# A change to a kernel

A Trainium2 kernel in raw Bass. Each change is traced through the code before it is run; then its result is given, and at the end why.

## The inputs

From the reference program:

~~~python
kernel_name = 'mk_metaformer_d2_conv_nchw256_r4_e4d76e'
~~~

The reference program's inputs, by name, type and shape:

~~~text
x: float32 [8, 64, 24, 24]
L0_conv_w11: float32 [32, 64]
L0_conv_g1: float32 [32]
L0_conv_b1: float32 [32]
L0_conv_m1: float32 [32]
L0_conv_v1: float32 [32]
L0_conv_w12: float32 [64, 496]
L0_conv_g2: float32 [64]
L0_conv_b2: float32 [64]
L0_conv_m2: float32 [64]
L0_conv_v2: float32 [64]
L0_conv_wfc: float32 [64, 128]
L0_conv_bfc: float32 [64]
L0_ffn_Wr: float32 [64, 8]
L0_ffn_br: float32 [8]
L0_ffn_W1: float32 [8, 64, 128]
L0_ffn_b1: float32 [8, 128]
L0_ffn_W2: float32 [8, 128, 64]
L0_ffn_b2: float32 [8, 64]
L0_ffn_gamma: float32 [64]
L0_ffn_beta: float32 [64]
L1_conv_w: float32 [64, 64, 3, 3]
L1_ffn_Wg: float32 [64, 8]
L1_ffn_bg: float32 [8]
L1_ffn_W1: float32 [8, 64, 256]
L1_ffn_b1: float32 [8, 256]
L1_ffn_W2: float32 [8, 256, 64]
L1_ffn_b2: float32 [8, 64]
~~~

## The kernel

This version passes the check below. Parts that the changes do not touch are left out, as marked.

~~~python
from contextlib import ExitStack
import numpy as np
import concourse.bass as bass
from concourse import mybir
BATCH, CH, HT, WD = 8, 64, 24, 24
PIX = HT * WD
MID = 32
EXP = 8
F0 = 128
F1 = 256
HID = F1 // 128
PAIRS = BATCH // 2
COLS = PAIRS * PIX
BANK = 384
TILE = 128
NT = COLS // TILE
NCH = COLS // BANK
CT = BANK // TILE
GROUPS = 2
GCH = NCH // GROUPS
GCOLS = COLS // GROUPS
GTILES = NT // GROUPS
GN = 2 * GTILES
PIECES = 4
PIECE = BANK // PIECES
HALFPIX = PIX // 2
ROWS = HT // 2
GT = 4
# ... lines 29 to 41 left out
AX = mybir.AxisListType.X
EARLY = {
    "center": 128, "piece_mean": 4 * 32, "bn1": 4, "bn2": 4, "bfc": 1, "piece_rows": 4 * 128, "w11": 128,
# ... lines 45 to 51 stand in the diff
    "conv": TAPS * CH, "wg": 2 * EXP, "bg": EXP, "order": EXP, "b1": UNITS, "b2": EXP,
    "w1": EXP * F1, "w2": UNITS * CH,
}
def places(table):
    out, at = {}, 0
# ... lines 57 to 70 left out
def images_in(c):
    return c * BANK // PIX
def pieces(c):
    out, a = [], c * BANK
    while a < (c + 1) * BANK:
        p, y0 = a // PIX, a % PIX // WD
        ny = min(HT - y0, ((c + 1) * BANK - a) // WD)
# ... lines 78 to 85 stand in the diff
STEPS = len(SPANS) * TEAMS * BLOCKS
RING = 2
HELD = 4
# ... lines 89 to 97 stand in the diff
SLOTS = 8
GROUP_BANK = [0, 6]
CONV_PAIR = [1, 2, 1, 2, 3, 3, 3, 3]
LOGIT_BANK = [3, 6]
TURN_BANK = [[4, 5, 4], [7, 6, 7]]
def batch_of(i, c):
    return next(b for b, cs in enumerate(BATCHES[i]) if c in cs)
# ... lines 105 to 108 left out
def ln_bank(i, c):
    return LN_BANK[i][c] if i < 2 else GROUP_BANK[c // GCH] + (c % GCH + i) % 2
# ... lines 111 to 118 left out
ROOT1_AT, SPREAD1_AT, SUM1_AT = 16.5, 18.5, 21
# ... lines 120 to 125 left out
def first_stages():
    out = []
    for c in range(NCH):
# ... lines 129 to 139 stand in the diff
    return [("constants",), ("unread", 11)] + RAMP + [step for _, step in sorted(out, key=lambda o: o[0])] + [("router",), ("route_logits",), ("route_loads",), ("route_picks",)]
def first_mixture(pairs):
# ... lines 142 to 171 left out
    at = NORM_AT
# ... lines 173 to 179 left out
    at = GATE_AT
# ... lines 181 to 186 left out
    at = [(q, g, b) for q in range(len(SPANS)) for g in range(TEAMS) for b in range(BLOCKS)]
    out = [(n / 2, ("hidden", *at[n])) for n in range(STEPS)] + [(n / 2 + 0.74, ("down", *at[n])) for n in range(STEPS)]
    return sorted(out, key=lambda o: o[0])
# ... lines 190 to 218 left out
def build(nc, x, early_in, mix0_in, late_in, gates_hbm, out):
# ... lines 220 to 223 left out
    with ctx:
        def sb(name, shape, dt=F32):
            return ctx.enter_context(nc.sbuf_tensor(name, shape, dt))
        def sem(name):
            return ctx.enter_context(nc.semaphore(name))
# ... lines 229 to 231 left out
        def E(name, rows=128):
            return early[0:rows, at_e[name][0]:at_e[name][1]]
        def M(name, rows=128):
            return mix0[0:rows, at_m[name][0]:at_m[name][1]]
        def L(name, rows=128):
            return late[0:rows, at_l[name][0]:at_l[name][1]]
        conv_hl = sb("conv_hl", [128, TAPS, 2, CH], F32R)
        X = sb("X", [128, COLS])
        D = sb("D", [128, COLS])
        Q = sb("Q", [128, COLS])
# ... lines 242 to 251 stand in the diff
        amp = sb("amp", [128, NCH, 2, BANK])
        amp_flat = amp[:, :, :, :].rearrange("p c h n -> p (c h n)")
        moved = sb("moved", [128, SLOTS, 2, BANK])
        rl1 = sb("rl1", [32 * PIECES, PIECE])
        rl1sq = sb("rl1sq", [32 * PIECES, 2, PIECE])
        h1 = sb("h1", [128, 4, PIX])
        gram = h1[:, :, 0:BANK]
        yraw = sb("yraw", [128, COLS])
        w1sel = sb("w1sel", [128, PAIRS, 2, F0])
# ... lines 261 to 268 stand in the diff
        pickd = sb("pickd", [8, 2, BATCH, 2])
        pickb = sb("pickb", [128, BATCH * 2])
        picki = sb("picki", [1, BATCH * 2], I32)
# ... lines 272 to 275 left out
        w2sel = sb("w2sel", [128, BATCH, 2, CH])
        w2b1sel = sb("w2b1sel", [128, 4 * PAIRS, CH + 1])
        img = sb("img", [128, BATCH, PADN], F32R)
# ... lines 279 to 285 stand in the diff
        PS = ctx.enter_context(nc.psum_tensor("PS", [128, 8, 512], F32))
        def pair(k, n=BANK, lo=0, hi=128):
            return PS[lo:hi, 2 * k:2 * k + 2, 0:n]
# ... lines 289 to 292 left out
        def icols(t, p, lo=0, hi=128):
            return t[lo:hi, p * PIX:(p + 1) * PIX].rearrange("p (j n) -> p j n", j=2)
        def two(t):
# ... lines 296 to 302 stand in the diff
        root = sem("root")
        LN = [{k: sem(f"ln{i}_{k}") for k in
               ("centered", "squared", "copied", "summed", "rooted", "inverted", "spread", "normed", "high", "low")}
# ... lines 306 to 316 stand in the diff
        x2_done = sem("x2_done")
        img0 = sem("img0")
        conv_w = sem("conv_w")
        conv_mm, conv_low, conv_a, x3_done = sem("conv_mm"), sem("conv_low"), sem("conv_a"), sem("x3_done")
        lg_mm, gt, gt_act = sem("lg_mm"), sem("gt"), sem("gt_act")
        gT_mm, gT_done = sem("gT_mm"), sem("gT_done")
        gates_out = [sem(f"gates_out{g}") for g in range(GROUPS)]
# ... lines 324 to 326 left out
        stored = sem("stored")
        def down_bank(m):
            return 6 if m >= BOTH_FROM and m % 2 else 4
        def hid(n, half):
            return h2[n // 2 % 2][:, 2 * (n % 2) + half, :]
# ... lines 332 to 345 stand in the diff
            ov = out.rearrange("(h p) c y z -> h c p (y z)", h=2)
            sp.dma_start(early[:, 0:at_e["piece_rows"][0]], early_in[:, 0:at_e["piece_rows"][0]]).then_inc(first_ld, 16)
            for p in range(PAIRS):
                sp.dma_start(X[0:64, p * PIX:(p + 1) * PIX], xv[p, 0]).then_inc(x_in[p], 16)
                if p == 1:
                    sp.dma_start(early[:, at_e["piece_rows"][0]:at_e["l1_sum"][0]], early_in[:, at_e["piece_rows"][0]:at_e["l1_sum"][0]]).then_inc(rows_ld, 16)
# ... lines 352 to 364 stand in the diff
                    for half in range(2):
                        src = gates_hbm[EXP * half + e0:EXP * half + e1, a:a + n].unsqueeze(0).to_broadcast([64, e1 - e0, n])
                        sp.dma_start(gB[q % 2][64 * half:64 * half + 64, e0:e1, 0:n], src).then_inc(gB_in[q][k], 16)
            def store(q):
                a, n = SPANS[q]
                sp.wait_ge(o_add, EXP * (q + 1))
                count = 0
# ... lines 372 to 384 left out
            for q in range(len(SPANS)):
                if q + 2 < len(SPANS):
                    sp.wait_ge(o_mul, EXP * (q + 1))
                    gates_over_channels(q + 2)
                sent += store(q)
# ... lines 390 to 395 stand in the diff
                    for p in range(images_for(c)):
                        pe.wait_ge(x_in[p], 32)
                    if same_bank(0, c) is not None:
                        pe.wait_ge(LN[0]["normed"], same_bank(0, c) + 1)
# ... lines 400 to 409 left out
                else:
# ... lines 411 to 420 left out
                    if k < 2 and i > 2:
                        pe.wait_ge(LN[i - 1]["normed"], GCH * g + k + 2)
                    if k == 2:
                        pe.wait_ge(LN[i]["squared"], c - 1)
                        pe.wait_ge(LN[i]["copied"], c - 1)
# ... lines 426 to 434 stand in the diff
                pe.wait_ge(LN[i]["squared"], cs[-1] + 1)
                for c in cs:
                    if ln_bank(i, c) == bank:
                        pe.wait_ge(LN[i]["copied"], c + 1)
                mean = E("piece_mean").rearrange("p (k m) -> p k m", k=PIECES)
                for k in range(PIECES):
                    for j, c in enumerate(cs):
                        a = c * BANK + k * PIECE
                        mm = pe.matmul(PS[32 * j:32 * j + 32, bank, BANK:BANK + PIECE], mean[:, k], Q[:, a:a + PIECE],
# ... lines 444 to 469 left out
            def amplify(c):
# ... lines 471 to 478 left out
            def l1(c):
                pe.wait_ge(early_ld, 16)
                pe.wait_ge(amp_done, 2 * c + 2)
                w = E("l1_sum").rearrange("p (k m) -> p k m", k=PIECES)
                for half in range(2):
                    for k in range(PIECES):
# ... lines 485 to 490 stand in the diff
                    pe.wait_ge(LN[0]["normed"], 4)
                elif t == 0 and c > 1:
                    pe.wait_ge(y_copied, c - 1)
                w = E("w12").rearrange("p (t o) -> p t o", t=GT)[:, t]
                for half in range(2):
# ... lines 496 to 501 stand in the diff
                    pe.wait_ge(LN[0]["normed"], (3, 5)[c])
                else:
                    pe.wait_ge(x1_done, c - 1)
                sel = E("half_rows").rearrange("p (k m) -> p k m", k=PIECES)
                for k in range(PIECES):
                    mm = pe.matmul(PS[:, FC_BANK[c % 2], k * PIECE:(k + 1) * PIECE], sel[:, k], rl1sq[:, c % 2, :], start=True, stop=True,
                                   skip_group_check=True)
                mm.then_inc(l1_bc, 1)
            def fc(c):
                pe.wait_ge(y_act, c + 1)
                pe.matmul(psum(FC_BANK[c % 2]), E("wfcx"), N[:, chunk(c)], start=True, stop=False)
                pe.matmul(psum(FC_BANK[c % 2]), E("wfcy"), yraw[:, chunk(c)], start=False, stop=True).then_inc(fc_mm, 1)
# ... lines 514 to 520 stand in the diff
            def route_picks():
                pe.wait_ge(rt, RT_PICKED)
                pe.matmul(PS[:, 4, 16:32], M("ones8", 8), pickd[:, 0, :, :].rearrange("p b c -> p (b c)"),
                          start=True, stop=True).then_inc(rt_pe, 1)
            def weights():
# ... lines 526 to 528 left out
                pe.matmul(PS[0:8, 5, 0:8], r8[:, 14, :], M("eye8", 8), start=True, stop=True,
                          skip_group_check=True).then_inc(rt_pe, 1)
            def bias():
                pe.wait_ge(rt, RT_WDT)
                for half in range(2):
                    mm = pe.matmul(PS[64 * half:64 * half + 64, 5, 16:16 + PAIRS], M("b2", 8), wdT[:, PAIRS * half:PAIRS * half + PAIRS],
                                   start=True, stop=True, skip_group_check=True)
                mm.then_inc(rt_pe, 1)
            def hidden0(n):
# ... lines 538 to 548 left out
                for j in range(2):
                    a = p * PIX + j * HALFPIX
                    for half in range(2):
                        q = slice(64 * half, 64 * half + 64)
                        mm = pe.matmul(PS[:, 2 * hidden0_pair(n + half) + j, 0:HALFPIX], w1sel[q, p, k, :], N[q, a:a + HALFPIX],
# ... lines 554 to 559 stand in the diff
                if k == 0:
                    if p == 0:
                        pe.wait_ge(rt, RT_B2)
                    else:
                        pe.wait_ge(f0_res, p)
                for j in range(2):
                    for half in range(2):
                        mm = pe.matmul(PS[64 * half:64 * half + 64, 4 + j, 0:HALFPIX], w2sel[:, PAIRS * half + p, k, :],
# ... lines 568 to 573 stand in the diff
                pe.wait_ge(conv_w, 2)
                pe.wait_ge(LN[3]["high"], chunks_for(p))
                pe.wait_ge(LN[3]["low"], chunks_for(p))
                if n == 0:
                    pe.wait_ge(f0_act, 4 * PAIRS)
# ... lines 579 to 587 left out
                for j in range(2):
                    for tap in range(TAPS):
                        dy, dx = tap // 3, tap % 3
                        mm = pe.matmul(PS[:, 2 * k + j, 0:HALFPIX], conv_hl[:, tap, :, :].rearrange("p a o -> p (a o)"),
# ... lines 592 to 594 left out
            def logits(g):
# ... lines 596 to 598 left out
                for t in range(GTILES * g, GTILES * (g + 1)):
                    n = 2 * (t - GTILES * g)
                    mm = pe.matmul(PS[:, LOGIT_BANK[g], EXP * n:EXP * (n + 2)], N[:, t * TILE:(t + 1) * TILE], L("wg"), start=True, stop=True)
                mm.then_inc(lg_mm, 1)
            def turn(g, q):
                pe.wait_ge(gt, GT_ALL * (g + 1))
                if q == 2:
# ... lines 606 to 614 stand in the diff
                pe.wait_ge(late_ld, 16)
                pe.wait_ge(LN[4]["normed"], chunks_under(q))
                if n < RING:
                    pe.wait_ge(conv_a, 4)
                    pe.wait_ge(gt, GT_LOGITS)
# ... lines 620 to 622 left out
                for half in range(2):
                    rows = slice(64 * half, 64 * half + 64)
                    for r in range(TEAM):
                        u = (TEAM * g + r) * F1 + 64 * b
                        mm = pe.matmul(PS[64 * r:64 * r + 64, 2 * (n % RING) + half, 0:w], L("w1")[rows, u:u + 64], N[rows, a:a + w],
# ... lines 628 to 659 left out
        def _(act):
            def load_table(function):
                act.activation(unread[:, :], eps[:, 0:1], function)
# ... lines 663 to 673 left out
            def moments(i, c):
                act.wait_ge(LN[i]["centered"], c + 1)
                act.activation(cols(Q, c), psum(ln_bank(i, c)), ACT.Square).then_inc(LN[i]["squared"], 1)
                act.activation(cols(D, c), psum(ln_bank(i, c)), ACT.Copy).then_inc(LN[i]["copied"], 1)
            def root_(i, b):
                if i < 2:
                    n = 32 * len(BATCHES[i][b])
# ... lines 681 to 693 stand in the diff
                act.wait_ge(LN[i]["normed"], c + 1)
                act.wait_ge(img0, 1)
                for p, y0, ny in pieces(c):
                    a = p * PIX + y0 * WD
                    for half in range(2):
                        q = slice(64 * half, 64 * half + 64)
                        iv = img[q, PAIRS * half + p, :].rearrange("p (y z) -> p y z", z=PADW)
                        last = act.activation(iv[:, 1 + y0:1 + y0 + ny, 1:1 + WD],
                                              N[q, a:a + ny * WD].rearrange("p (y z) -> p y z", z=WD), ACT.Copy)
                last.then_inc(LN[i]["high"], 1)
            def amplify(c):
                act.wait_ge(fold, 2)
                for half in range(2):
# ... lines 707 to 712 stand in the diff
                    act.activation(cols(yraw, c), psum(Y_BANK[c % 2]), ACT.Copy).then_inc(y_copied, 1)
            def fc(c):
                act.wait_ge(y_scaled, c + 1)
                act.activation(cols(yraw, c), cols(yraw, c), ACT.Relu, bias=bnw[:, 7:8], scale=bnw[:, 6:7]).then_inc(y_act, 1)
            def router():
                act.wait_ge(rt, RT_L1)
# ... lines 719 to 727 stand in the diff
                for half in range(2):
                    b = PAIRS * half + p
# ... lines 730 to 750 left out
            def conv(n):
                p, half = n // 2, n % 2
                act.wait_ge(conv_mm, n + 1)
                act.activation(icols(clow, p, 64 * half, 64 * half + 64),
# ... lines 755 to 763 stand in the diff
                act.wait_ge(late_ld, 16)
                if n < HELD:
                    act.wait_ge(f0_out, 2 * PAIRS)
                else:
                    act.wait_ge(f1_out, n - HELD + 1)
                for half in range(2):
                    act.wait_ge(f1_mm, 2 * n + half + 1)
# ... lines 771 to 777 stand in the diff
                if name in part:
# ... lines 779 to 790 stand in the diff
                b = PAIRS + p
                w1 = M("w1").rearrange("p (e f) -> p e f", e=EXP)
# ... lines 793 to 809 left out
        def _(ve):
# ... lines 811 to 814 left out
            def then(ins, s=rt):
                ins.then_inc(s, 1)
                step[s.name] = step.get(s.name, 0) + 1
                ve.wait_ge(s, step[s.name])
# ... lines 819 to 835 left out
            def root_(i, b):
                if i < 2:
                    n = 32 * len(BATCHES[i][b])
                    ve.wait_ge(LN[i]["rooted"], b + 1)
                    ve.reciprocal(rows[0:n, ROWS_AT[i] + b, :], roots[0:n, ROWS_AT[i] + b, :]).then_inc(LN[i]["inverted"], 1)
                    return
# ... lines 842 to 856 stand in the diff
                ve.wait_ge(LN[i]["copied"], c + 1)
                if i == 2:
                    ve.scalar_tensor_tensor(out=cols(N, c), in0=psum(ln_bank(i, c)), scalar=M("gamma"), in1=cols(D, c),
                                            op0=ALU.mult, op1=ALU.mult).then_inc(LN[2]["normed"], 1)
# ... lines 861 to 872 stand in the diff
                ve.wait_ge(LN[i]["high"], c + 1)
                ve.wait_ge(LN[i]["normed"], c + 1)
                for half in range(2):
                    q = slice(64 * half, 64 * half + 64)
                    o = slice(64 - 64 * half, 128 - 64 * half)
                    for p, y0, ny in pieces(c):
# ... lines 879 to 881 left out
                        last = ve.tensor_tensor(lv[:, 1 + y0:1 + y0 + ny, 1:1 + WD],
# ... lines 883 to 885 left out
            def l1(c):
                ve.wait_ge(l1_mm, c + 1)
                if c > 1:
                    ve.wait_ge(l1_bc, c - 1)
                ve.tensor_scalar(rl1[:, :], PS[0:32 * PIECES, AMP_BANK[0], BANK:BANK + PIECE], 1e-12, None, ALU.max).then_inc(l1_max, 1)
# ... lines 891 to 903 stand in the diff
                                 ALU.mult).then_inc(gram_done, 1)
            def spread_l1(c):
                ve.wait_ge(y_copied, c + 1)
                ve.wait_ge(l1_bc, c + 1)
                ve.tensor_tensor(cols(yraw, c), psum(FC_BANK[c % 2]), cols(yraw, c), ALU.mult).then_inc(y_scaled, 1)
            def fc(c):
                ve.wait_ge(fc_mm, c + 1)
# ... lines 911 to 920 stand in the diff
                then(ve.tensor_reduce(r8[:, 1, 0:1], r8[:, 0, :], AX, ALU.max, negate=True))
                assert step[rt.name] == RT_L1
                ve.wait_ge(rt_act, 1)
# ... lines 924 to 932 left out
                diag = M("diag", 8).rearrange("p (b k) -> p b k", b=BATCH)
                wide = [8, BATCH, 2]
# ... lines 935 to 937 left out
                assert step[rt.name] == RT_PICKED
                then(ve.tensor_scalar(r8[:, 6, :], best8[:, :], best8[:, 0:1], None, ALU.subtract))
                assert step[rt.name] == RT_L2
# ... lines 941 to 956 stand in the diff
                then(ve.tensor_tensor(r8[:, 14, :], r8[:, 14, :], r8[:, 15, :], ALU.add))
                assert step[rt.name] == RT_WD
                ve.wait_ge(rt_pe, 4)
# ... lines 960 to 969 left out
            def pick_w1(b):
                w1 = M("w1").rearrange("p (e f) -> p e f", e=EXP)
                ve.wait_ge(mix0_ld, 16)
                for k in range(2):
                    e = ve.value_load(picki[0:1, 2 * b + k:2 * b + k + 1], min_val=0, max_val=EXP - 1)
                    ve.tensor_copy(w1sel[0:64, b, k, :], w1[0:64, bass.ds(e, 1), :]).then_inc(sel_w1, 1)
# ... lines 976 to 989 left out
            def gate(g, k):
# ... lines 991 to 1001 left out
                elif k == 1:
# ... lines 1003 to 1005 left out
                    then(ve.tensor_tensor(pick1[:, :, :], key[:, :, :], gmx[:, 1, :].unsqueeze(2).to_broadcast(wide),
                                          ALU.is_equal), gt)
# ... lines 1008 to 1034 stand in the diff
                m = TEAMS * q + g
                a, w = SPANS[q]
# ... lines 1037 to 1042 left out
                for r in range(TEAM):
                    e = TEAM * g + r
                    ve.scalar_tensor_tensor(out=tmp[r][:, 0:w], in0=PS[:, down_bank(m) + r, 0:w], scalar=L("b2")[:, e:e + 1],
                                            in1=gB[q % 2][:, e, 0:w], op0=ALU.add, op1=ALU.mult).then_inc(o_mul, 1)
                for r in range(TEAM):
                    ve.wait_ge(o_mul, TEAM * m + r + 1)
                    if r:
# ... lines 1050 to 1056 stand in the diff
                if name in part:
                    part[name](*at)
def halves(a):
    return np.concatenate([a, a], axis=0)
# ... lines 1061 to 1068 left out
    at, n = places(table)
# ... lines 1070 to 1078 left out
    first, second = np.triu_indices(MID, k=1)
# ... lines 1080 to 1089 left out
def packed(v):
# ... lines 1091 to 1093 left out
        for half in range(2):
# ... lines 1095 to 1100 left out
        for half in range(2):
# ... lines 1102 to 1104 left out
    diag = np.zeros((8, BATCH, 2), np.float32)
    diag[np.arange(8), np.arange(8)] = 1
# ... lines 1107 to 1121 left out
    mix0 = pack(MIX0, {
        "wr": halves(v["L0_ffn_Wr"]),
        "br": np.stack([v["L0_ffn_br"]] * 8),
# ... lines 1125 to 1130 stand in the diff
        "beta": halves(column(v["L0_ffn_beta"])),
        "w1": halves(v["L0_ffn_W1"].transpose(1, 0, 2)),
# ... lines 1133 to 1154 left out
    gates_hbm = nc.dram_tensor("gates_hbm", (2 * EXP, COLS), F32, kind="Internal").ap()
    build(nc, *aps, gates_hbm, out)
    return run_bass_kernel_spmd(nc, [arrays], core_ids=[0]).results[0]["out"]
~~~

## The check

Each version is built for the chip and then run in the instruction-level simulator with its race detector on. The run must end, and the outputs must be finite and agree with the reference within bounds. A version can fail by a data race, a semaphore race, a deadlock, NaN or inf, wrong values, a read of memory that it has not written, or a refusal by the build. The simulator fills memory that was never written with NaN and refuses most reads of bytes that still belong to an earlier tile.

## Change 1, to the kernel above

~~~diff
--- before.py
+++ after.py
@@ -45,7 +45,7 @@
     "l1_sum": 4 * 32, "w12": GT * CH, "half_rows": 4 * 128, "wfcy": 128, "wfcx": 128, "ident": 128,
 }
 MIX0 = {
-    "wr": EXP, "br": EXP, "iota": EXP, "eye8": 8, "diag": 16,
+    "wr": EXP, "br": EXP, "iota": EXP, "eye8": 8, "diag": 16, "half": BATCH,
     "ones8": 128, "b2": CH, "gamma": 1, "beta": 1, "w1": EXP * F0, "w2b1": EXP * (CH + 1),
 }
 LATE = {
@@ -78,8 +78,8 @@
         out.append((p, y0, ny))
         a += ny * WD
     return out
-RT_SUM, RT_L1, RT_SOFT1, RT_PICKED, RT_L2, RT_IDX, RT_DIFF, RT_WD, RT_WB, RT_WDT, RT_B2 = 1, 3, 5, 11, 12, 13, 15, 22, 23, 24, 25
-GT_LOGITS, GT_EXP, GT_ALL = 1, 3, 17
+RT_SUM, RT_L1, RT_SOFT1, RT_PICKED, RT_L2, RT_IDX, RT_DIFF, RT_WD, RT_WB, RT_WDT, RT_B2 = 1, 3, 5, 11, 12, 13, 15, 21, 22, 23, 24
+GT_LOGITS, GT_APART, GT_ALL = 1, 9, 18
 GATE_PIECES = 4
 FAR = 3e38
 SPANS = [(0, 512), (512, 512), (1024, 512), (1536, 512), (2048, 256)]
@@ -89,9 +89,9 @@
 BOTH_FROM = 7
 GATE_LOADS = [[(0, 2), (2, 4), (4, 8)]] + [[(0, 8)]] * (len(SPANS) - 1)
 LN_BANK = [[6, 7, 5, 0, 1, 6], [7, 6, 7, 6, 7, 6]]
-BATCHES = [[[0], [1, 2], [3, 4, 5]]] + [[[0, 1, 2], [3, 4, 5]]] * 4
-ROWS_AT = [0, 3, 5, 5, 5]
-SUMS_BANK = [[6, 7, 0], [7, 7]]
+BATCHES = [[[0], [1, 2], [3, 4, 5]], [[0, 1, 2], [3, 4], [5]]] + [[[0, 1, 2], [3, 4, 5]]] * 3
+ROWS_AT = [0, 3, 6, 6, 6]
+SUMS_BANK = [[6, 7, 0], [7, 7, 6]]
 AMP_BANK = [2, 3]
 Y_BANK = [4, 0]
 FC_BANK = [5, 1]
@@ -129,11 +129,11 @@
         for (name, *at), pos in STAGE1.items():
             if (name, *at, c) not in RAMP:
                 out.append((8 * c + pos, (name, *at, c)))
-        if c in (2, 5):
-            out.append((8 * c + ROOT1_AT, ("root", 1, c // GCH)))
-            for k in range(c - 2, c + 1):
+        b = batch_of(1, c)
+        if c == BATCHES[1][b][-1]:
+            out.append((8 * c + ROOT1_AT, ("root", 1, b)))
+            for k in BATCHES[1][b]:
                 out.append((8 * c + SPREAD1_AT + 0.3 * (k - c), ("spread", 1, k)))
-                out.append((8 * c + SUM1_AT + 0.1 * (k - c), ("image_sums", k)))
         for t in range(GT):
             out.append((8 * c + 2 * t, ("products", c, t)))
             out += [(8 * c + 2 * t + SHIFTED_AT + SHIFTED_STEP * half, ("shifted", 8 * c + 2 * t + half)) for half in range(2)]
@@ -242,10 +242,9 @@
         N = sb("N", [128, COLS])
         vary = sb("vary", [32 * GCH, PIECE])
         work = sb("work", [32 * GCH, PIECE])
-        roots = sb("roots", [32 * GCH, 5, PIECE])
-        rows = sb("rows", [32 * GCH, 5 + GROUPS, PIECE])
+        roots = sb("roots", [32 * GCH, 6, PIECE])
+        rows = sb("rows", [32 * GCH, 6 + GROUPS, PIECE])
         fill = sb("fill", [128, 128])
-        sumless = sb("sumless", [128, PAIRS - 1, PIX])
         eps = sb("eps", [128, 2])
         bnw = sb("bnw", [128, 8])
         unread = sb("unread", [128, 1])
@@ -261,8 +260,8 @@
         h0 = amp_flat[:, 0:COLS].rearrange("p (s n) -> p s n", s=4)
         tmp = [D[:, 0:512], D[:, 512:1024]]
         clow = amp_flat[:, COLS:2 * COLS]
-        imsum = sb("imsum", [128, PAIRS])
-        msum = sb("msum", [128, BATCH])
+        imsum = sb("imsum", [128, 2, PAIRS])
+        msum = sb("msum", [128, 2, BATCH])
         r8 = sb("r8", [8, 16, 8])
         pick = sb("pick", [8, 2, 8])
         pickv = sb("pickv", [8, 4])
@@ -279,7 +278,9 @@
         lg, key, gcmp, gw, pick1 = (yraw[:, q * GN * EXP:(q + 1) * GN * EXP].rearrange("p (n e) -> p n e", e=EXP)
                                     for q in range(5))
         gmx = sb("gmx", [128, 3, GN])
-        gT = yraw[0:2 * EXP, 5 * GN * EXP:5 * GN * EXP + GCOLS]
+        apart = sb("apart", [128, 4, GN])
+        gw_flat = yraw[:, 3 * GN * EXP:5 * GN * EXP]
+        gT = yraw[0:96, 5 * GN * EXP:5 * GN * EXP + GCOLS // 3].rearrange("p (q n) -> p q n", q=3)
         gB = [moved[:, :, :, :].rearrange("p s a n -> p (s a n)")[:, 0:EXP * 512].rearrange("p (e n) -> p e n", e=EXP),
               img[:, :, :].rearrange("p b n -> p (b n)")[:, 0:EXP * 512].bitcast(F32).rearrange("p (e n) -> p e n", e=EXP)]
         h2 = [h1, h0]
@@ -296,7 +297,7 @@
             return t.rearrange("p (j n) -> p j n", j=2)
         x_in = [sem(f"x_in{i}") for i in range(PAIRS)]
         first_ld, rows_ld, early_ld, mix0_ld, late_ld = sem("first_ld"), sem("rows_ld"), sem("early_ld"), sem("mix0_ld"), sem("late_ld")
-        filled = sem("filled")
+        filled, still = sem("filled"), sem("still")
         bn_a, bn_b = sem("bn_a"), sem("bn_b")
         fold = sem("fold")
         epsset = sem("epsset")
@@ -306,11 +307,11 @@
               for i in range(5)]
         amp_mm, amp_done = sem("amp_mm"), sem("amp_done")
         moved_in = [sem(f"moved_in{i}") for i in range(SLOTS)]
+        moved_sw = [sem(f"moved_sw{i}") for i in range(SLOTS)]
         l1_mm, l1_max, l1_inv, l1_sq, l1_bc = sem("l1_mm"), sem("l1_max"), sem("l1_inv"), sem("l1_sq"), sem("l1_bc")
         gram_done, y_mm, y_copied = sem("gram_done"), sem("y_mm"), sem("y_copied")
         y_scaled, y_act, fc_mm, x1_done = sem("y_scaled"), sem("y_act"), sem("fc_mm"), sem("x1_done")
         rt, rt_pe, rt_act = sem("rt"), sem("rt_pe"), sem("rt_act")
-        msum0, im_sum = sem("msum0"), sem("im_sum")
         sel_w1, sel_w1p, sel_w2, sel_b1 = sem("sel_w1"), sem("sel_w1p"), sem("sel_w2"), sem("sel_b1")
         sel_w2p, sel_b1p = sem("sel_w2p"), sem("sel_b1p")
         f0_mm, f0_act, f0_out, f0_res = sem("f0_mm"), sem("f0_act"), sem("f0_out"), sem("f0_res")
@@ -332,14 +333,15 @@
         def hidden0_pair(n):
             return (0, 1, 3)[n % 3] if n < 8 else (1, 3)[n % 2]
         xv = x.rearrange("(h p) c y z -> p h c (y z)", h=2)
-        def shift_group(queue, c, t):
+        def shift_group(queue, landed, c, t, parts):
             n = GT * c + t
             queue.wait_ge(amp_done, 2 * c + 2)
             if n >= SLOTS:
                 queue.wait_ge(gram_done, 2 * (n - SLOTS) + 2)
-            for s in range(4):
+            for s in parts:
                 d = shift_of(t, s)
-                queue.dma_start(moved[MID * s:MID * s + MID, n % SLOTS, :, :], amp[d:d + MID, c, :, :]).then_inc(moved_in[n % SLOTS], 16)
+                rows = MID // 2 if d == MID // 2 else MID
+                queue.dma_start(moved[MID * s:MID * s + rows, n % SLOTS, :, :], amp[d:d + rows, c, :, :]).then_inc(landed[n % SLOTS], 16)
         block = ctx.enter_context(nc.Block())
         @block.sync
         def _(sp):
@@ -352,13 +354,15 @@
             sp.dma_start(early[:, at_e["l1_sum"][0]:], early_in[:, at_e["l1_sum"][0]:]).then_inc(early_ld, 16)
             sp.dma_start(mix0[:, :], mix0_in).then_inc(mix0_ld, 16)
             for c in range(NCH):
-                for t in range(GT - 1):
-                    shift_group(sp, c, t)
+                for t in range(GT):
+                    shift_group(sp, moved_in, c, t, (0, 1))
             sp.dma_start(late[:, :], late_in).then_inc(late_ld, 16)
             def gates_to_hbm(g):
                 sp.wait_ge(gT_done, 3 * (g + 1))
-                sp.dma_start(gates_hbm[:, GCOLS * g:GCOLS * (g + 1)], gT).then_inc(gates_out[g], 16)
-                sp.wait_ge(gates_out[g], 16)
+                dst = gates_hbm[:, GCOLS * g:GCOLS * (g + 1)].rearrange("e (q k n) -> k e q n", q=3, k=3)
+                for k in range(3):
+                    sp.dma_start(dst[k], gT[32 * k:32 * k + 2 * EXP]).then_inc(gates_out[g], 16)
+                sp.wait_ge(gates_out[g], 48)
             def gates_over_channels(q):
                 a, n = SPANS[q]
                 for k, (e0, e1) in enumerate(GATE_LOADS[q]):
@@ -390,6 +394,7 @@
             sp.wait_ge(stored, 16 * sent)
         @block.tensor
         def _(pe):
+            spare = [(4, filled, 1)]
             def center(i, c):
                 if i == 0:
                     pe.wait_ge(first_ld, 16)
@@ -426,9 +431,11 @@
                 src = yraw if i == 2 else X
                 pe.matmul(psum(ln_bank(i, c)), E("center"), src[:, chunk(c)], start=True, stop=True).then_inc(LN[i]["centered"], 1)
             def unread(n):
+                bank, read, count = spare[-1]
                 pe.wait_ge(filled, 1)
+                pe.wait_ge(read, count)
                 for _ in range(n):
-                    pe.matmul(PS[:, 4, BANK:BANK + 128], fill[:, :], fill[:, :], start=True, stop=True, skip_group_check=True)
+                    pe.matmul(PS[:, bank, BANK:BANK + 128], fill[:, :], fill[:, :], start=len(spare) == 1, stop=True, skip_group_check=True)
             def root_(i, b):
                 cs = BATCHES[i][b]
                 bank = sums_bank(i, b)
@@ -485,6 +492,8 @@
                         mm = pe.matmul(PS[32 * k:32 * k + 32, AMP_BANK[0], BANK:BANK + PIECE], w[:, half], amp[:, c, half, k * PIECE:(k + 1) * PIECE],
                                        start=half == 0, stop=half == 1, skip_group_check=True)
                 mm.then_inc(l1_mm, 1)
+                if c == NCH - 1:
+                    spare.append((AMP_BANK[0], l1_max, NCH))
             def products(c, t):
                 pe.wait_ge(gram_done, 8 * c + 2 * t + 2)
                 if t == 0 and c == 1:
@@ -496,6 +505,8 @@
                     mm = pe.matmul(PS[64 * half:64 * half + 64, Y_BANK[c % 2], 0:BANK], w, gram[:, 2 * (t % 2) + half, :],
                                    start=t == 0, stop=t == GT - 1, skip_group_check=True)
                 mm.then_inc(y_mm, 1)
+                if t == GT - 1 and Y_BANK[c % 2] == spare[-1][0]:
+                    spare.append((4, y_copied, c + 1))
             def spread_l1(c):
                 pe.wait_ge(l1_sq, c + 1)
                 if c < 2:
@@ -514,7 +525,9 @@
             def route_logits():
                 pe.wait_ge(mix0_ld, 16)
                 pe.wait_ge(rt, RT_SUM)
-                pe.matmul(PS[0:8, 4, 0:8], msum[:, :], M("wr"), start=True, stop=True).then_inc(rt_pe, 1)
+                for a in range(2):
+                    mm = pe.matmul(PS[0:8, 4, 0:8], msum[:, a, :], M("wr"), start=a == 0, stop=a == 1)
+                mm.then_inc(rt_pe, 1)
             def route_loads():
                 pe.wait_ge(rt, RT_SOFT1)
                 pe.matmul(PS[0:8, 4, 8:16], M("ones8", 8)[:, 0:8], r8[:, 4, :], start=True, stop=True).then_inc(rt_pe, 1)
@@ -554,6 +567,8 @@
                                        start=True, stop=True)
                         if j == 1:
                             mm.then_inc(f0_mm, 1)
+                if n == 0:
+                    spare.append((4, rt, RT_IDX))
             def down0(p, k):
                 pe.wait_ge(f0_act, 4 * p + 2 * k + 2)
                 pe.wait_ge((sel_w2, sel_w2p)[p // 2], 2 * (2 * (p % 2) + 1) + k + 1)
@@ -568,6 +583,8 @@
                                        h0[:, 2 * k + half, j * HALFPIX:(j + 1) * HALFPIX], start=k == 0, stop=k == 1,
                                        skip_group_check=True)
                 mm.then_inc(f0_out, 1)
+                if k == 1:
+                    spare.append((4, f0_res, p + 1))
             def conv(n):
                 p, half = n // 2, n % 2
                 k = CONV_PAIR[n]
@@ -606,9 +623,11 @@
                     pe.wait_ge(gT_done, 3 * g + 1)
                 for k in range(3):
                     t = 3 * q + k
-                    mm = pe.matmul(PS[0:16, TURN_BANK[g][q], k * TILE:(k + 1) * TILE],
-                                   gw[:, 2 * t:2 * t + 2, :].rearrange("p a e -> p (a e)"), E("ident"), start=True, stop=True)
+                    mm = pe.matmul(PS[32 * k:32 * k + 32, TURN_BANK[g][q], 0:TILE], gw_flat[:, 2 * EXP * t:2 * EXP * (t + 2)], E("ident"),
+                                   start=True, stop=True, skip_group_check=True)
                 mm.then_inc(gT_mm, 1)
+                if TURN_BANK[g][q] == 4:
+                    spare.append((4, gT_done, 3 * g + q + 1))
             def hidden(q, g, b):
                 n = (TEAMS * q + g) * BLOCKS + b
                 a, w = SPANS[q]
@@ -681,13 +700,8 @@
                     act.wait_ge(LN[i]["summed"], b + 1)
                     act.activation(roots[0:n, ROWS_AT[i] + b, :], PS[0:n, sums_bank(i, b), BANK:BANK + PIECE], ACT.Sqrt,
                                    bias=eps[0:n, i:i + 1]).then_inc(LN[i]["rooted"], 1)
-                    if (i, b) == (1, 1):
+                    if (i, b) == (1, 2):
                         load_table(ACT.Exp)
-            def image_sums(c):
-                for p in range(images_in(c), images_in(c + 1)):
-                    if p < PAIRS - 1:
-                        act.wait_ge(LN[1]["normed"], c + 1)
-                        act.activation(sumless[:, p, :], N[:, p * PIX:(p + 1) * PIX], ACT.Copy, accum_out=imsum[:, p:p + 1]).then_inc(im_sum, 1)
             def parts(i, c):
                 if i != 3:
                     return
@@ -707,6 +721,9 @@
                     act.wait_ge(amp_mm, 2 * c + half + 1)
                     act.activation(amp[:, c, half, :], psum(AMP_BANK[half]), ACT.Relu, bias=bnw[:, 3:4],
                                    scale=bnw[:, 2:3]).then_inc(amp_done, 1)
+            def l1(c):
+                act.wait_ge(l1_inv, c + 1)
+                act.activation(rl1sq[:, c % 2, :], rl1sq[:, c % 2, :], ACT.Square).then_inc(l1_sq, 1)
             def products(c, t):
                 if t == GT - 1:
                     act.wait_ge(y_mm, GT * (c + 1))
@@ -719,9 +736,9 @@
                 act.activation(r8[:, 3, :], r8[:, 0, :], ACT.Exp, bias=r8[:, 1, 0:1], accum_out=r8[:, 2, 0:1]).then_inc(rt_act, 1)
                 act.wait_ge(rt, RT_L2)
                 act.activation(r8[:, 7, :], r8[:, 6, :], ACT.Exp, accum_out=r8[:, 2, 1:2]).then_inc(rt_act, 1)
+                load_table(ACT.Gelu)
                 act.wait_ge(rt, RT_DIFF)
-                act.activation(r8[:, 12, 1:2], r8[:, 12, 0:1], ACT.Exp).then_inc(rt_act, 1)
-                load_table(ACT.Gelu)
+                act.activation(r8[:, 12, 1:2], r8[:, 12, 0:1], ACT.Tanh, scale=0.5).then_inc(rt_act, 1)
             def select(p):
                 act.wait_ge(rt, RT_IDX)
                 w2b1 = M("w2b1").rearrange("p (e n) -> p e n", e=EXP)
@@ -755,9 +772,9 @@
                                pair(CONV_PAIR[n], HALFPIX, 64 - 64 * half, 128 - 64 * half), ACT.Copy,
                                scale=1.0 / TAPS).then_inc(conv_low, 1)
             def gate(g, k):
-                if k == 0:
-                    act.wait_ge(gt, GT_ALL * g + GT_EXP)
-                    act.activation(gw[:, :, :], gcmp[:, :, :], ACT.Exp).then_inc(gt_act, 1)
+                if k == 2:
+                    act.wait_ge(gt, GT_ALL * g + GT_APART)
+                    act.activation(apart[:, 1, :], apart[:, 0, :], ACT.Tanh, scale=0.5).then_inc(gt_act, 1)
             def hidden(q, g, b):
                 n = (TEAMS * q + g) * BLOCKS + b
                 w = SPANS[q][1]
@@ -771,7 +788,7 @@
                     act.activation(hid(n, half)[:, 0:w], PS[:, 2 * (n % RING) + half, 0:w], ACT.Gelu,
                                    bias=L("b1")[:, BLOCKS * g + b:BLOCKS * g + b + 1]).then_inc(f1_act, 1)
             part = {"split_conv": split_conv, "constants": constants, "moments": moments, "root": root_,
-                    "image_sums": image_sums, "parts": parts, "amplify": amplify,
+                    "parts": parts, "amplify": amplify, "l1": l1,
                     "products": products, "fc": fc, "router": router, "select": select, "select_scaled": select_scaled, "hidden0": hidden0, "conv": conv, "gate": gate,
                     "hidden": hidden}
             for name, *at in order("ACT"):
@@ -779,12 +796,14 @@
                     part[name](*at)
         @block.gpsimd
         def _(pool):
+            last = moved[MID * 3:MID * 4, :, :, :].rearrange("p (r t) h n -> p t r (h n)", t=GT)
+            pool.memset(last[:, GT - 1], 0.0).then_inc(still, 1)
+            pool.wait_ge(still, 1)
             pool.memset(img[:, :, :].bitcast(F32).rearrange("p b n -> p (b n)"), 0.0).then_inc(img0, 1)
-            pool.memset(msum[:, :], 0.0).then_inc(msum0, 1)
             for c in range(NCH):
-                shift_group(pool, c, GT - 1)
+                for t in range(GT):
+                    shift_group(pool, moved_sw, c, t, (2, 3))
             pool.wait_ge(img0, 1)
-            pool.wait_ge(msum0, 1)
             pool.wait_ge(mix0_ld, 16)
             pool.wait_ge(rt, RT_IDX)
             for p in range(PAIRS):
@@ -842,15 +861,17 @@
                 y = rows[:, ROWS_AT[i] + b, :]
                 ve.wait_ge(LN[i]["summed"], b + 1)
                 src = PS[0:32 * GCH, sums_bank(i, b), BANK:BANK + PIECE]
-                then(ve.tensor_scalar(vary[:, :], src, 1e-6 if i == 3 else 1e-5, None, ALU.add), root)
+                then(ve.tensor_scalar(vary[:, :], src, 1e-6 if i == 3 else 1e-5, 64 / 9, ALU.add, ALU.mult), root)
                 then(ve.tensor_scalar(y.bitcast(I32), vary[:, :].bitcast(I32), -0.5, float(0x5F3759DF), ALU.mult, ALU.add), root)
-                for k in range(3):
-                    then(ve.tensor_tensor(work[:, :], y, y, ALU.mult), root)
-                    then(ve.scalar_tensor_tensor(out=work[:, :], in0=work[:, :], scalar=-0.5, in1=vary[:, :],
-                                                 op0=ALU.mult, op1=ALU.mult), root)
-                    last = ve.scalar_tensor_tensor(out=y, in0=work[:, :], scalar=1.5, in1=y, op0=ALU.add, op1=ALU.mult)
-                    if k < 2:
-                        then(last, root)
+                then(ve.tensor_tensor(work[:, :], y, y, ALU.mult), root)
+                then(ve.scalar_tensor_tensor(out=work[:, :], in0=work[:, :], scalar=-0.5, in1=vary[:, :],
+                                             op0=ALU.mult, op1=ALU.mult), root)
+                then(ve.scalar_tensor_tensor(out=y, in0=work[:, :], scalar=1.5, in1=y, op0=ALU.add, op1=ALU.mult), root)
+                then(ve.tensor_tensor(work[:, :], y, y, ALU.mult), root)
+                then(ve.tensor_tensor(work[:, :], work[:, :], vary[:, :], ALU.mult), root)
+                then(ve.scalar_tensor_tensor(out=work[:, :], in0=work[:, :], scalar=-10 / 3, in1=work[:, :],
+                                             op0=ALU.add, op1=ALU.mult), root)
+                last = ve.scalar_tensor_tensor(out=y, in0=work[:, :], scalar=5.0, in1=y, op0=ALU.add, op1=ALU.mult)
                 last.then_inc(LN[i]["inverted"], 1)
             def spread(i, c):
                 ve.wait_ge(LN[i]["spread"], c + 1)
@@ -861,12 +882,15 @@
                     ve.wait_ge(LN[2]["normed"], c + 1)
                     ve.scalar_tensor_tensor(out=cols(X, c), in0=cols(N, c), scalar=M("beta"), in1=cols(X, c),
                                             op0=ALU.add, op1=ALU.add).then_inc(x2_done, 1)
+                elif i == 1:
+                    for p, y0, ny in pieces(c):
+                        a, n = p * PIX + y0 * WD, ny * WD
+                        k = 0 if y0 == 0 else 1
+                        last = ve.scalar_tensor_tensor(out=N[:, a:a + n], in0=PS[:, ln_bank(1, c), a - c * BANK:a - c * BANK + n], scalar=1.0,
+                                                       in1=D[:, a:a + n], op0=ALU.mult, op1=ALU.mult, accum_out=imsum[:, k, p:p + 1])
+                    last.then_inc(LN[1]["normed"], 1)
                 else:
                     ve.tensor_tensor(cols(N, c), psum(ln_bank(i, c)), cols(D, c), ALU.mult).then_inc(LN[i]["normed"], 1)
-            def image_sums(c):
-                if c == NCH - 1:
-                    ve.wait_ge(LN[1]["normed"], c + 1)
-                    ve.tensor_reduce(imsum[:, PAIRS - 1:PAIRS], N[:, COLS - PIX:COLS], AX, ALU.add).then_inc(im_sum, 1)
             def parts(i, c):
                 if i != 3:
                     return
@@ -891,13 +915,12 @@
                 ve.wait_ge(l1_max, c + 1)
                 q = rl1sq[:, c % 2, :]
                 ve.reciprocal(q, rl1[:, :]).then_inc(l1_inv, 1)
-                ve.wait_ge(l1_inv, c + 1)
-                ve.tensor_tensor(q, q, q, ALU.mult).then_inc(l1_sq, 1)
             def shifted(n):
                 c, t, half = n // 8, n // 2 % 4, n % 2
                 k = GT * c + t
                 ve.wait_ge(amp_done, 2 * c + 2)
-                ve.wait_ge(moved_in[k % SLOTS], 64 * (k // SLOTS + 1))
+                ve.wait_ge(moved_in[k % SLOTS], 32 * (k // SLOTS + 1))
+                ve.wait_ge(moved_sw[k % SLOTS], 32 * (k // SLOTS + 1))
                 if n >= 4:
                     ve.wait_ge(y_mm, n // 2 - 1)
                 ve.tensor_tensor(gram[:, 2 * (t % 2) + half, :], moved[:, k % SLOTS, half, :], amp[:, c, half, :],
@@ -911,10 +934,12 @@
                 ve.scalar_tensor_tensor(out=cols(X, c), in0=psum(FC_BANK[c % 2]), scalar=E("bfc"), in1=cols(X, c),
                                         op0=ALU.add, op1=ALU.add).then_inc(x1_done, 1)
             def router():
-                ve.wait_ge(msum0, 1)
-                ve.wait_ge(im_sum, PAIRS)
-                ve.tensor_copy(msum[0:64, 0:PAIRS], imsum[0:64, :])
-                then(ve.tensor_copy(msum[64:128, PAIRS:BATCH], imsum[64:128, :]))
+                ve.wait_ge(mix0_ld, 16)
+                ve.wait_ge(LN[1]["normed"], NCH)
+                each = [128, 2, 2, PAIRS]
+                then(ve.tensor_tensor(msum[:, :, :].rearrange("p a (h b) -> p a h b", h=2), imsum[:, :, :].unsqueeze(2).to_broadcast(each),
+                                      M("half").rearrange("p (h b) -> p h b", h=2).unsqueeze(1).to_broadcast(each), ALU.mult))
+                assert step[rt.name] == RT_SUM
                 ve.wait_ge(rt_pe, 1)
                 then(ve.scalar_tensor_tensor(out=r8[:, 0, :], in0=PS[0:8, 4, 0:8], scalar=1.0 / PIX, in1=M("br", 8),
                                              op0=ALU.mult, op1=ALU.add))
@@ -941,16 +966,15 @@
                 ve.wait_ge(rt_pe, 3)
                 then(ve.tensor_copy(picki[:, :], PS[0:1, 4, 16:32]))
                 assert step[rt.name] == RT_IDX
+                pick_w1(0)
                 ve.wait_ge(rt_act, 2)
                 then(ve.reciprocal(r8[:, 1, 2:3], r8[:, 2, 1:2]))
                 then(ve.tensor_scalar(r8[:, 12, 0:1], r8[:, 7, 1:2], r8[:, 7, 0:1], r8[:, 1, 2:3], ALU.subtract, ALU.mult))
                 assert step[rt.name] == RT_DIFF
-                pick_w1(0)
                 then(ve.tensor_copy(expert, expert8[:, 0:2]))
                 ve.wait_ge(rt_act, 3)
-                then(ve.tensor_scalar(r8[:, 12, 2:3], r8[:, 12, 1:2], 1.0, None, ALU.add))
-                then(ve.reciprocal(pickv[:, 2:3], r8[:, 12, 2:3]))
-                then(ve.tensor_tensor(pickv[:, 3:4], r8[:, 12, 1:2], pickv[:, 2:3], ALU.mult))
+                for k in range(2):
+                    then(ve.tensor_scalar(pickv[:, 2 + k:3 + k], r8[:, 12, 1:2], (-0.5, 0.5)[k], 0.5, ALU.mult, ALU.add))
                 then(ve.tensor_scalar(r8[:, 15, :], M("iota", 8), expert[:, 0:1], weight[:, 0:1], ALU.is_equal, ALU.mult))
                 then(ve.tensor_scalar(r8[:, 14, :], M("iota", 8), expert[:, 1:2], weight[:, 1:2], ALU.is_equal, ALU.mult))
                 ve.tensor_tensor(pickd[:, 1, :, :], diag, weight.unsqueeze(1).to_broadcast(wide), ALU.mult)
@@ -1008,27 +1032,29 @@
                     then(ve.scalar_tensor_tensor(out=lg[:, :, :], in0=pick1[:, :, :], scalar=-FAR, in1=lg[:, :, :],
                                                  op0=ALU.mult, op1=ALU.add), gt)
                 elif k == 2:
-                    then(ve.tensor_reduce(gmx[:, 0, :], lg[:, :, :], AX, ALU.max), gt)
-                    then(ve.tensor_tensor(key[:, :, :], lg[:, :, :], gmx[:, 0, :].unsqueeze(2).to_broadcast(wide),
-                                          ALU.is_equal), gt)
+                    second = gmx[:, 2, :].unsqueeze(2).to_broadcast(wide)
+                    then(ve.tensor_reduce(gmx[:, 2, :], lg[:, :, :], AX, ALU.max), gt)
+                    then(ve.tensor_tensor(apart[:, 0, :], gmx[:, 2, :], gmx[:, 0, :], ALU.subtract), gt)
+                    assert step[gt.name] == GT_ALL * g + GT_APART
+                    then(ve.tensor_tensor(key[:, :, :], lg[:, :, :], second, ALU.is_equal), gt)
                     then(ve.tensor_tensor(key[:, :, :], key[:, :, :], order, ALU.mult), gt)
                     then(ve.tensor_reduce(gmx[:, 1, :], key[:, :, :], AX, ALU.max), gt)
                     then(ve.tensor_tensor(key[:, :, :], key[:, :, :], gmx[:, 1, :].unsqueeze(2).to_broadcast(wide),
                                           ALU.is_equal), gt)
-                    then(ve.tensor_tensor(pick1[:, :, :], pick1[:, :, :], key[:, :, :], ALU.add), gt)
                 else:
                     ve.wait_ge(gt_act, g + 1)
-                    then(ve.tensor_tensor(gw[:, :, :], gw[:, :, :], pick1[:, :, :], ALU.mult), gt)
-                    then(ve.tensor_reduce(gmx[:, 1, :], gw[:, :, :], AX, ALU.add), gt)
-                    then(ve.reciprocal(gmx[:, 2, :], gmx[:, 1, :]), gt)
-                    then(ve.tensor_tensor(gw[:, :, :], gw[:, :, :], gmx[:, 2, :].unsqueeze(2).to_broadcast(wide), ALU.mult), gt)
+                    for r in range(2):
+                        then(ve.tensor_scalar(apart[:, 2 + r, :], apart[:, 1, :], (-0.5, 0.5)[r], 0.5, ALU.mult, ALU.add), gt)
+                    then(ve.tensor_tensor(gw[:, :, :], pick1[:, :, :], apart[:, 2, :].unsqueeze(2).to_broadcast(wide), ALU.mult), gt)
+                    then(ve.tensor_tensor(key[:, :, :], key[:, :, :], apart[:, 3, :].unsqueeze(2).to_broadcast(wide), ALU.mult), gt)
+                    then(ve.tensor_tensor(gw[:, :, :], gw[:, :, :], key[:, :, :], ALU.add), gt)
                     assert step[gt.name] == GT_ALL * (g + 1)
             def turn(g, q):
                 n = 3 * g + q
                 if g and q == 0:
-                    ve.wait_ge(gates_out[0], 16)
+                    ve.wait_ge(gates_out[0], 48)
                 ve.wait_ge(gT_mm, n + 1)
-                ve.tensor_copy(gT[:, BANK * q:BANK * (q + 1)], PS[0:2 * EXP, TURN_BANK[g][q], 0:BANK]).then_inc(gT_done, 1)
+                ve.tensor_copy(gT[:, q, :], PS[0:96, TURN_BANK[g][q], 0:TILE]).then_inc(gT_done, 1)
             def down(q, g, b):
                 if b < BLOCKS - 1:
                     return
@@ -1050,7 +1076,7 @@
                         ve.wait_ge(o_add, TEAM * m + r)
                     ve.tensor_tensor(X[:, a:a + w], tmp[r][:, 0:w], X[:, a:a + w], ALU.add).then_inc(o_add, 1)
             part = {"split_conv": split_conv,
-                    "constants": constants, "image_sums": image_sums, "root": root_, "spread": spread, "parts": parts,
+                    "constants": constants, "root": root_, "spread": spread, "parts": parts,
                     "l1": l1, "shifted": shifted, "spread_l1": spread_l1, "fc": fc,
                     "router": router, "down0": down0, "conv": conv, "gate": gate, "turn": turn, "down": down}
             for name, *at in order("DVE"):
@@ -1125,6 +1151,7 @@
         "iota": np.stack([np.arange(EXP, dtype=np.float32)] * 8),
         "eye8": np.eye(8, dtype=np.float32),
         "diag": diag,
+        "half": np.repeat(np.eye(2, dtype=np.float32), 64, axis=0).repeat(PAIRS, axis=1),
         "ones8": np.ones((8, 128), np.float32),
         "b2": v["L0_ffn_b2"],
         "gamma": halves(column(v["L0_ffn_gamma"])),
~~~

### Trace

**Step 1. Hunks in order.**
- MIX0 gains `half` (8 columns).
- RT constants from WD onward drop by one; GT_EXP becomes GT_APART = 9, and GT_ALL = 18.
- LN 1 batches become [0,1,2], [3,4], [5]; ROWS_AT = [0,3,6,6,6]; SUMS_BANK[1] = [7,7,6].
- Stage 1 emits root/spread per batch; `image_sums` is removed.
- `roots` goes to 6 and `rows` to 8; `sumless` goes; `imsum`, `msum` gain an axis; `apart`, `gw_flat` are new; `gT` is on 96 partitions.
- New semaphores `still`, `moved_sw`; `msum0`, `im_sum` removed.
- `shift_group` is split: sync takes parts 0,1, gpsimd takes 2,3, and shift 16 copies 16 rows over a memset.
- Gates go to DRAM in three DMAs.
- Dummy matmuls `unread` use `spare`.
- Router logits become two matmuls, turns go to three quadrants, and the l1 square moves to ScalarE.
- Softmaxes become Tanh; the reciprocal root formula changes; LN 1 spread gives `accum_out`.

**Step 2. Space.** COLS = 2304, GN = 18. Added bytes per partition: 32 + 384 + 384 + 288 + 16 + 32. Removed: 3·576·4 = 6912. The total shrinks. Nine semaphores are added and two removed.

**Step 3. Moved slots.** n = 4c + t, slot n % 8. Each slot use gets 2·16 = 32 on each semaphore. First use (k=0) waits 32 and 32; k=8 waits 64 and 64; k=23 waits 32·3 = 96 on slot 7, its third use. Could a later round's increments fill an earlier wait? Round two is issued only after `gram_done >= 2(n-8)+2`, which follows VectorE's wait on the earlier full count. Closed by that wait.

**Step 4. Unwritten rows 112..127.** `last` groups slots as (r t), so index 3 is slots 3 and 7, exactly where t = 3 falls. `shift_of` is not printed; 16 shifts for 4·4 places, with 496 pairs = 15·32 + 16, fit d = 16 at (3,3). Rows 112..127 stay zero, since no other DMA of t = 3 reaches them. VectorE's read is ordered: gpsimd waits `still`, then issues the DMAs that raise `moved_sw`. Pairs (i, i+16) with i < 16 lie in the copied rows; the weight packing is left out and decides whether it uses those rows.

**Step 5. LN 1 batches.** Roots are emitted at c = 2, 4, 5. Row indices are 3,4,5; later norms use 6,7 of 8. For b = 1 sums go to bank 7, chunk 4's bank, and `copied` is waited for it. For b = 2 the sums go to bank 6, chunk 5's bank, likewise waited. Does center(1,5) overwrite spread(1,3) in bank 6? The spread is at 32+18.5−0.3 = 50.2; the position and waits of center for i = 1 are in left-out lines. The old code had the same need for chunk 3 after chunk 1, so such a wait must have some form; whether it covers chunk 5 is unseen.

**Step 6. Image sums.** Chunk 0 is image 0 rows 0..15; chunk 1 is image 0 rows 16..23 and image 1 rows 0..7; chunk 2 is image 1 rows 8..23. Every image has one piece with y0 = 0 and one without, so both k are written for all four p. The router waits `LN[1]["normed"] >= 6`. `half` is 1 in columns 0..3 for the lower 64 rows and in 4..7 for the upper, so all of `msum` is written. Operands have three free dims. The two matmuls into bank 4 are start then stop, summing both parts.

**Step 7. Router count.** RT_DIFF 15; expert 16; two Tanh weights 17, 18; r8[15] 19; r8[14] 20; add 21 = RT_WD. The first weight is 0.5 − 0.5·tanh(d/2) = 1/(1+e^d); the second is its complement. The table load for Gelu ahead of Tanh affects which set is active.

**Step 8. Root formula.** V = 64/9·v. After one Newton step w = V·y², and (w² − 10/3·w + 5)·y equals 8/3 of the third-order estimate of 1/√V, hence 1/√v. An error of 0.0018 becomes about 1.5e-8. Each dependent step passes through `then`.

**Step 9. l1.** VectorE raises `l1_inv`, ScalarE waits for it, squares in place and raises `l1_sq`, which TensorE awaits. Overwriting `rl1sq[c % 2]` is covered by `l1_bc >= c-1`. VectorE no longer waits `l1_inv`, so may `rl1` be overwritten while the previous reciprocal reads it? Both are on VectorE, where the next op, unless it is not held, starts after the pipe drains, as the Trainium skill's VectorE page says. That page's warning concerns read after write, and this is a write after a read. Likely closed for the data; whether the detector asks more is not shown.

**Step 10. Dummy matmuls.** The list starts at (4, filled). products(0,3), (2,3), (4,3) append y_copied 1, 3, 5 if bank 4 is still last; l1(5) appends bank 2 with l1_max 6. Bank 2 is rewritten by hidden0 (pair 1), after which the entry is (4, rt, 13). Could a dummy clear open bits? Once `spare` is longer than one, start is False. The Trainium skill's PSUM page says such a write adds or overwrites per element and clears nothing. The added waits, the first entry's `filled` apart, are for reads whose matmuls precede in TensorE's stream, so no cycle is visible.

**Step 11. Gate count.** The old total 17 minus k=2's six and k=3's four leaves 7. New: max 8, subtract 9 = GT_APART; then 10..13; k=3 gives 14, 15, 16, 17, 18 = GT_ALL. `gmx[:,0]` still holds the first maximum, as `gmx[:,1]` serves k = 1. `apart` reuse in group 1 is held by `gt_act` and `gt`.

**Step 12. Turn.** For t = 8 the slice is columns 128..160, past gw's 144 into `pick1`, which is written and finite. Does gate(1,1) rewrite `pick1` while turn(0,2) reads? The order lines are left out. Formerly ScalarE rewrote `gw` for group 1 after only gt 20, raised in VectorE's k = 0. For that to be race free, turn(0,2)'s reads had to precede it; the pick1 write comes later in VectorE's stream. Valid rows are 0..15 of each quadrant. `gT` q,n and DRAM column 384q + 128k + n agree with t = 3q + k. Three DMAs give 48, the value of both printed waits.

**Step 13. Weighing.** No printed line yields a fault. The riskiest new access is `pick1` read through `gw_flat`, closed for writing by `pe.wait_ge(gt, GT_ALL * (g + 1))`; next is bank 6 reuse at center(1,5), whose wait is unseen. `accum_out` on `scalar_tensor_tensor` is a smaller doubt. The forecast is a pass.

Verdict before the run: it passes the check (chance of passing: 75 in 100).

### Result

The version passed the check.

## Why change 1 passed

A near version failed with a data race:

~~~text
RaceCondition: Serialization hazard (Pool instruction with Q7 core 0 writing SBUF partitions 96-111 then Pool instruction with Q7 core 6 writing SBUF partitions 96-111): the earlier instruction is Pool instruction #5 and engine Pool is only synchronized with Pool instructions through #4 when the current instruction issues; two Q7 cores both reading, or both writing, the same 16 SBUF partitions at the same time can corrupt data and hang the Pool engine (seen on trn2 hardware). Make the Pool engine wait for the earlier instruction's completion before it issues the current one.
Earlier instruction:
[cut]
~~~

From that version to this one (the hunks that bear on the fault; 5 others are left out):

~~~diff
--- before.py
+++ after.py
@@ -798,9 +799,9 @@
             last = moved[MID * 3:MID * 4, :, :, :].rearrange("p (r t) h n -> p t r (h n)", t=GT)
             pool.memset(last[:, GT - 1], 0.0).then_inc(still, 1)
+            pool.wait_ge(still, 1)
             pool.memset(img[:, :, :].bitcast(F32).rearrange("p b n -> p (b n)"), 0.0).then_inc(img0, 1)
-            pool.wait_ge(still, 1)
             for c in range(NCH):
                 for t in range(GT):
-                    shift_group(pool, c, t, (2, 3))
+                    shift_group(pool, moved_sw, c, t, (2, 3))
             pool.wait_ge(img0, 1)
             pool.wait_ge(mix0_ld, 16)
~~~

The riskiest place is the pair of neighbouring memsets at the head of the gpsimd block. `last = moved[MID * 3:MID * 4, ...]` starts at partition 96, and a Pool compute instruction counts its Q7 cores from that start. Core 0 therefore writes partitions 96-111 and core 1 writes 112-127. The `img` memset starts at partition 0, so there core 6 writes 96-111 and core 7 writes 112-127. The buffers differ, but different cores write the same 16 partitions.

The Trainium skill's GPSIMD page says consecutive Pool instructions are no barrier between cores. The rule against two cores both writing the same 16 partitions comes from the message.

In the passing version `pool.wait_ge(still, 1)` stands between the two memsets, so the first has completed before the second is issued. The near version had the same wait after the `img` memset, where it protected only the later DMAs. Its message names this core 0 and core 6 pair on 96-111.

The near version's call of `shift_group` on gpsimd passes no semaphore, so both queues likely raised `moved_in`; its other lines are left out. `moved_sw` separates them. The message says nothing about that sharing, and it was not run apart from the memset fault.

On a chip. No chip run of this version is shown, and a pass in the simulator leaves that open.

The trace in hindsight. The pass was forecast, but the risk that mattered was never examined. Step 4 uses "gpsimd waits `still`" only to order the zeroed rows before the DMAs, an order the near version also had. The `img` memset, the Pool neighbour writing the same partitions through other cores, appears in no step, and step 13 names `pick1` as riskiest instead.

Steps 4, 5 and 12 rest partly on left-out lines: `shift_of` and the weight packing, the waits of center for i = 1, and the stage order. Steps 5 and 12 also infer safety from the older code. The pass settles these doubts for the check, including step 9's write after read and step 13's `accum_out`.

To carry over. When a Pool compute instruction on a partition range not starting at 0 is put beside another Pool instruction, map cores to partitions from each operand's start. If different cores write the same 16 partitions, look for a completion wait between the two, even when the buffers differ.
